# A change to a kernel

A Trainium2 kernel in raw Bass. Each change is traced through the code before it is run; then its result is given, and at the end why.

## The reference

~~~python
import numpy as np
import jax
import jax.numpy as jnp
def _softmax(x, axis=-1):
    return jax.nn.softmax(x, axis=axis)
def _gelu(x):
    return jax.nn.gelu(x, approximate=True)
def _silu(x):
    return jax.nn.silu(x)
def _sigmoid(x):
    return jax.nn.sigmoid(x)
def _layernorm(x, axis=-1, eps=1e-05):
    m = jnp.mean(x, axis=axis, keepdims=True)
    v = jnp.var(x, axis=axis, keepdims=True)
    return (x - m) / jnp.sqrt(v + eps)
def _scatter_add(tgt, idx, src, axis=0):
    return tgt.at[idx].add(src)
def _segment_sum(src, seg, n):
    return jax.ops.segment_sum(src, seg, n)
kernel_name = 'mk_adaln_d1_jaxref_r4_b2df3d'
def setup_inputs(seed: int=0):
    np.random.seed(seed)
    _w = jnp.asarray
    def _L0_attn_setup():
        import jax, jax.numpy as jnp
        import numpy as np
        EMBED = 256
        HEADS = 16
        HEAD_DIM = EMBED // HEADS
        RANK = 8
        ALPHA = 16
        SCALE_LORA = ALPHA / RANK
        def _lora_linear(x, W, b, A, B):
            return x @ W.T + b + SCALE_LORA * (x @ A.T @ B.T)
        key = jax.random.key(seed)
        ks = jax.random.split(key, 17)
        d = {'x': jax.random.normal(ks[0], (2, 512, EMBED), dtype=jnp.float32)}
        names = ['q', 'k', 'v', 'o']
        i = 1
        for n in names:
            d[f'W{n}'] = jax.random.normal(ks[i], (EMBED, EMBED), dtype=jnp.float32) * 0.02
            i += 1
            d[f'b{n}'] = jnp.zeros((EMBED,), dtype=jnp.float32)
            d[f'A{n}'] = jax.random.normal(ks[i], (RANK, EMBED), dtype=jnp.float32) * 0.02
            i += 1
            d[f'B{n}'] = jax.random.normal(ks[i], (EMBED, RANK), dtype=jnp.float32) * 0.02
            i += 1
        return d
    _L0_attn_in = _L0_attn_setup()
    def _L0_ffn_setup():
        import jax, jax.numpy as jnp
        import numpy as np
        B, S, H, F, E = (1, 512, 256, 512, 8)
        def _swiglu(x, wg, wu, wd):
            return jax.nn.silu(x @ wg.T) * (x @ wu.T) @ wd.T
        key = jax.random.key(seed)
        ks = jax.random.split(key, 8)
        sc = 1.0 / np.sqrt(H)
        scf = 1.0 / np.sqrt(F)
        return {'hidden_states': jax.random.normal(ks[0], (B, S, H), jnp.float32), 'gate_w': jax.random.normal(ks[1], (E, H), jnp.float32) * sc, 'shared_gate': jax.random.normal(ks[2], (F, H), jnp.float32) * sc, 'shared_up': jax.random.normal(ks[3], (F, H), jnp.float32) * sc, 'shared_down': jax.random.normal(ks[4], (H, F), jnp.float32) * scf, 'r_gate': jax.random.normal(ks[5], (E, F, H), jnp.float32) * sc, 'r_up': jax.random.normal(ks[6], (E, F, H), jnp.float32) * sc, 'r_down': jax.random.normal(ks[7], (E, H, F), jnp.float32) * scf}
    _L0_ffn_in = _L0_ffn_setup()
    _L0_c = _w((lambda *s: np.random.randn(*s).astype(np.float32) * 0.05)(2, 256))
    _L0_wmod = _w((lambda *s: np.random.randn(*s).astype(np.float32) * 0.05)(256, 6 * 256) * 256 ** (-0.5))
    _d = {'L0_attn_x': _L0_attn_in['x'], 'L0_attn_Wq': _L0_attn_in['Wq'], 'L0_attn_bq': _L0_attn_in['bq'], 'L0_attn_Aq': _L0_attn_in['Aq'], 'L0_attn_Bq': _L0_attn_in['Bq'], 'L0_attn_Wk': _L0_attn_in['Wk'], 'L0_attn_bk': _L0_attn_in['bk'], 'L0_attn_Ak': _L0_attn_in['Ak'], 'L0_attn_Bk': _L0_attn_in['Bk'], 'L0_attn_Wv': _L0_attn_in['Wv'], 'L0_attn_bv': _L0_attn_in['bv'], 'L0_attn_Av': _L0_attn_in['Av'], 'L0_attn_Bv': _L0_attn_in['Bv'], 'L0_attn_Wo': _L0_attn_in['Wo'], 'L0_attn_bo': _L0_attn_in['bo'], 'L0_attn_Ao': _L0_attn_in['Ao'], 'L0_attn_Bo': _L0_attn_in['Bo'], 'L0_ffn_gate_w': _L0_ffn_in['gate_w'], 'L0_ffn_shared_gate': _L0_ffn_in['shared_gate'], 'L0_ffn_shared_up': _L0_ffn_in['shared_up'], 'L0_ffn_shared_down': _L0_ffn_in['shared_down'], 'L0_ffn_r_gate': _L0_ffn_in['r_gate'], 'L0_ffn_r_up': _L0_ffn_in['r_up'], 'L0_ffn_r_down': _L0_ffn_in['r_down'], 'L0_c': _L0_c, 'L0_wmod': _L0_wmod}
    _x0 = _d['L0_attn_x']
    _d['L0_attn_x'] = jax.random.normal(jax.random.fold_in(jax.random.key(seed), 1), (2, 2048, 256), dtype=_x0.dtype)
    del _x0
    return _d
def reference(L0_attn_x, L0_attn_Wq, L0_attn_bq, L0_attn_Aq, L0_attn_Bq, L0_attn_Wk, L0_attn_bk, L0_attn_Ak, L0_attn_Bk, L0_attn_Wv, L0_attn_bv, L0_attn_Av, L0_attn_Bv, L0_attn_Wo, L0_attn_bo, L0_attn_Ao, L0_attn_Bo, L0_ffn_gate_w, L0_ffn_shared_gate, L0_ffn_shared_up, L0_ffn_shared_down, L0_ffn_r_gate, L0_ffn_r_up, L0_ffn_r_down, L0_c, L0_wmod):
    def _L0_attn_ref(x, Wq, bq, Aq, Bq, Wk, bk, Ak, Bk, Wv, bv, Av, Bv, Wo, bo, Ao, Bo):
        import jax, jax.numpy as jnp
        import numpy as np
        EMBED = 256
        HEADS = 16
        HEAD_DIM = EMBED // HEADS
        RANK = 8
        ALPHA = 16
        SCALE_LORA = ALPHA / RANK
        def _lora_linear(x, W, b, A, B):
            return x @ W.T + b + SCALE_LORA * (x @ A.T @ B.T)
        N, S, _ = x.shape
        Q = _lora_linear(x, Wq, bq, Aq, Bq).reshape(N, S, HEADS, HEAD_DIM)
        K = _lora_linear(x, Wk, bk, Ak, Bk).reshape(N, S, HEADS, HEAD_DIM)
        V = _lora_linear(x, Wv, bv, Av, Bv).reshape(N, S, HEADS, HEAD_DIM)
        energy = jnp.einsum('nqhd,nkhd->nhqk', Q, K) / jnp.sqrt(jnp.float32(HEAD_DIM))
        attn = jax.nn.softmax(energy, axis=-1)
        out = jnp.einsum('nhqk,nkhd->nqhd', attn, V).reshape(N, S, EMBED)
        return _lora_linear(out, Wo, bo, Ao, Bo)
    def _L0_ffn_ref(hidden_states, gate_w, shared_gate, shared_up, shared_down, r_gate, r_up, r_down):
        import jax, jax.numpy as jnp
        import numpy as np
        B, S, H, F, E = (1, 512, 256, 512, 8)
        def _swiglu(x, wg, wu, wd):
            return jax.nn.silu(x @ wg.T) * (x @ wu.T) @ wd.T
        b, s, h = hidden_states.shape
        x = hidden_states.reshape(-1, h)
        shared_out = _swiglu(x, shared_gate, shared_up, shared_down)
        logits = x @ gate_w.T
        top_id = jnp.argmax(logits, axis=-1)
        score = jax.nn.sigmoid(jnp.max(logits, axis=-1))
        xs = x * score[:, None]
        def body(acc, ws):
            wg, wu, wd, e = ws
            xe = jnp.where((top_id == e)[:, None], xs, 0.0)
            return (acc + _swiglu(xe, wg, wu, wd), None)
        acc0 = jnp.zeros_like(x)
        routed_out, _ = jax.lax.scan(body, acc0, (r_gate, r_up, r_down, jnp.arange(E)))
        return (shared_out + routed_out).reshape(b, s, h)
    x = L0_attn_x
    mod = (_silu(L0_c) @ L0_wmod).reshape(L0_c.shape[0], 6, 1, -1)
    sa, ca, ga, sb, cb, gb = (mod[:, 0], mod[:, 1], mod[:, 2], mod[:, 3], mod[:, 4], mod[:, 5])
    ga = (2 * (ga >= 0) - 1) * jnp.maximum(jnp.abs(ga), 0.25)
    gb = (2 * (gb >= 0) - 1) * jnp.maximum(jnp.abs(gb), 0.25)
    h = _layernorm(x, axis=-1) * (1 + ca) + sa
    x = x + ga * _L0_attn_ref(h, L0_attn_Wq, L0_attn_bq, L0_attn_Aq, L0_attn_Bq, L0_attn_Wk, L0_attn_bk, L0_attn_Ak, L0_attn_Bk, L0_attn_Wv, L0_attn_bv, L0_attn_Av, L0_attn_Bv, L0_attn_Wo, L0_attn_bo, L0_attn_Ao, L0_attn_Bo)
    h = _layernorm(x, axis=-1) * (1 + cb) + sb
    x = x + gb * _L0_ffn_ref(h, L0_ffn_gate_w, L0_ffn_shared_gate, L0_ffn_shared_up, L0_ffn_shared_down, L0_ffn_r_gate, L0_ffn_r_up, L0_ffn_r_down)
    return x
_drawn_inputs = setup_inputs
def setup_inputs(seed=0):
    import zlib
    import numpy as np
    out = dict(_drawn_inputs(seed))
    spreads = {'L0_attn_bq': (0.0, 0.8),
     'L0_attn_bk': (0.0, 2.0),
     'L0_attn_bv': (0.0, 0.755),
     'L0_attn_bo': (0.0, 0.758)}
    factors = {'L0_attn_Wq': 8.0,
     'L0_attn_Aq': 8.0,
     'L0_attn_Bq': 8.0,
     'L0_attn_Wk': 8.0,
     'L0_attn_Ak': 8.0,
     'L0_attn_Bk': 8.0,
     'L0_attn_Wv': 8.0,
     'L0_attn_Av': 8.0,
     'L0_attn_Bv': 8.0,
     'L0_attn_Wo': 6.094,
     'L0_attn_Ao': 8.0,
     'L0_attn_Bo': 8.0}
    for name, (base, spread) in spreads.items():
        noise = np.random.default_rng([zlib.crc32(name.encode()), seed]).standard_normal(out[name].shape)
        drawn = base * np.exp(spread * noise) if base else spread * noise
        out[name] = jnp.asarray(drawn.astype(out[name].dtype))
    for name, factor in factors.items():
        out[name] = (out[name] * factor).astype(out[name].dtype)
    return out
~~~

## The kernel

This version passes the check below. Parts that the changes do not touch are left out, as marked.

~~~python
from contextlib import ExitStack
import numpy as np
import concourse.bass as bass
from concourse import mybir
F32 = mybir.dt.float32
BF16 = mybir.dt.bfloat16
U32 = mybir.dt.uint32
ALU = mybir.AluOpType
ACT = mybir.ActivationFunctionType
AX = mybir.AxisListType
P = 128
B, S, D = 2, 2048, 256
H, DH = 16, 16
R = 8
LORA_SCALE = 2.0
F, E = 512, 8
T = B * S
HALF = D // P
FC = F // P
CH = 512
NCH = T // CH
CPB = S // CH
TPC = CH // P
NT = T // P
KT = S // P
NH = B * H
NTILE = NT + E - 1
NSLOT = NTILE * P
ZERO = 3
EPS = 1e-5
AHEAD = 2
HROWS = 4 * DH
LROWS = 2 * DH
# ... lines 34 to 47 stand in the diff
def wait(eng, semaphore, n):
    if not isinstance(n, int) or n > 0:
        eng.wait_ge(semaphore, n)
class Region:
    def __init__(self, nc, start, end):
        self.nc, self.at, self.end = nc, start, end
    def __call__(self, name, shape, dt=F32):
        size = int(np.prod(shape[1:])) * (2 if dt == BF16 else 4)
        t = self.nc.alloc_sbuf_tensor_at(name, shape, dt, offset=self.at)
        self.at += -(-size // 32) * 32
        assert self.at <= self.end, name
        return t
class Steps:
    def __init__(self, eng, sem):
        self.eng, self.sem, self.count, self.loop = eng, sem, 0, None
    def __call__(self, ins):
        ins.then_inc(self.sem, 1)
        self.count += 1
        self.eng.wait_ge(self.sem, self.count if self.loop is None else self.loop + self.count)
    def turns(self, index, per):
        self.loop, self.first = index * per, self.count
# ... lines 69 to 74 stand in the diff
    with ExitStack() as ctx:
        def sem(name):
            return ctx.enter_context(nc.semaphore(name))
        ps = ctx.enter_context(nc.psum_tensor("ps", [P, 8, 512], F32))
        def scratch(name, shape, dt=F32):
            return nc.dram_tensor(name, shape, dt, kind="Internal").ap()
        qk_dram = scratch("qk_parts", (2, 3, B * D, S), BF16)
        o_dram = scratch("head_out", (NH, P, CH))
        rl_dram = scratch("inverse_sums", (NH * CPB, CH))
# ... lines 84 to 86 left out
        xs_dram = scratch("sorted_in", (NSLOT, XW))
        top = nc.sbuf_usable_end // 32 * 32
        queries_at = top - NB * 2 * 2 * HS
# ... lines 90 to 92 left out
        ident = held("ident", [P, P])
# ... lines 94 to 96 left out
        rowmod = held("rowmod", [P, B, 4, D])
# ... lines 98 to 102 left out
        zero_row = held("zero_row", [P, XW])
# ... lines 104 to 107 left out
        r = Region(nc, stage_at, experts_at)
        v_all = r("v_all", [P, NT, D])
        order = ((NH - 2) % NB, (NH - 3) % NB, (NH - 1) % NB)
        vs = {n: r(f"vs{n}", [P, KT, 32]) for n in order[:2]}
        k_high, k_low = {}, {}
        for n in order:
            k_high[n], k_low[n] = r(f"k_high{n}", [P, S], BF16), r(f"k_low{n}", [P, S], BF16)
        vs[order[2]] = r(f"vs{order[2]}", [P, KT, 32])
        mb = buffers("mb", [KT, 2, P], BF16, r, NB)
# ... lines 117 to 123 stand in the diff
        q_low = buffers("q_low", [P, HS], BF16, r, NB)
        r = Region(nc, experts_at, queries_at)
        cT = r("cT", [P, HALF, B])
# ... lines 127 to 136 left out
        gtmp_at = r.at
        x_t = buffers("x_t", [P, TPC, D], F32, r)
        xn = buffers("xn", [P, TPC, D], F32, r)
        hT = buffers("hT", [P, HALF, CH], F32, r)
        qf = buffers("qf", [P, CH], F32, r, UQ)
        parts = buffers("parts", [P, 3, CH], BF16, r, UQ)
# ... lines 143 to 148 stand in the diff
        loA = r("loA", [R, 4, D])
        loB = r("loB", [R, 4, D])
        r = Region(nc, experts_at, top)
        rgT = r("rgT", [P, E, HALF, F])
        ruT = r("ruT", [P, E, HALF, F])
        rdT = r("rdT", [P, E, FC, D])
        late_at = experts_at - 4 * (P + NT * E)
        r = Region(nc, late_at, experts_at)
        before = r("before", [P, P])
# ... lines 158 to 236 left out
        s_stack = [sem(f"s_stack{p}") for p in range(NB)]
        s_rows = sem("s_rows")
        s_ones = sem("s_ones")
# ... lines 240 to 245 stand in the diff
        s_exp_free = sem("s_exp_free")
        s_prob_free = sem("s_prob_free")
        s_head = sem("s_head")
        s_hstore = sem("s_hstore")
        s_expert = sem("s_expert")
        s_zero = sem("s_zero")
# ... lines 252 to 301 left out
        def hold(eng):
            eng.sem_inc(s_hold, 1)
# ... lines 304 to 307 left out
        rows = lambda dram, t, n: dram[bass.ds(t * P, n * P), :].rearrange("(t p) d -> p t d", p=P)
# ... lines 309 to 311 left out
        def moments(dve, step, g, u, nth):
            dve.wait_ge(s_x[u], 16 * (nth + 1))
# ... lines 314 to 320 left out
        def normalize(dve, step, g, u):
            dve.wait_ge(s_std, g + 1)
            step(dve.reciprocal(std[:], std[:]))
            wait(dve, s_xn_free, g - 1)
# ... lines 325 to 328 left out
        def setup_sync(sp):
            for dst, src in first_loads[:-1]:
                sp.dma_start(dst[:], src).then_inc(s_const, 16)
            sp.dma_start(wT[:], io["wT"]).then_inc(s_wT, 16)
            sp.dma_start(x_t[1][:], rows(io["x"], TPC, TPC)).then_inc(s_x[1], 16)
            dst, src = first_loads[-1]
            sp.dma_start(dst[:], src).then_inc(s_bv, 16)
            sp.wait_ge(s_norm, 1)
            sp.dma_start(x_t[0][:], rows(io["x"], 2 * TPC, TPC)).then_inc(s_x[0], 16)
            sp.dma_start(wmod[:, :, 512:], io["wmod"][:, :, 512:]).then_inc(s_wrow, 16)
        def setup_scalar(act):
            act.dma_start(x_t[0][:], rows(io["x"], 0, TPC)).then_inc(s_x[0], 16)
            act.dma_start(wmod[:, :, 0:512], io["wmod"][:, :, 0:512]).then_inc(s_wmod, 16)
# ... lines 342 to 360 left out
        def setup_vector(dve, step):
# ... lines 362 to 364 left out
            dve.sem_inc(s_eps, 1)
# ... lines 366 to 372 left out
            for m in range(4):
                dst = wqkv[:, m] if m < 3 else woT[:]
                w = dve.scalar_tensor_tensor(dst.rearrange("p k d -> p (k d)"), ps[:, 4 + m, :], LORA_SCALE,
                                             wT[:, m].rearrange("p k d -> p (k d)"), ALU.mult, ALU.add)
            w.then_inc(s_weff, 1)
            dve.wait_ge(s_mcol, 1)
            step(dve.tensor_copy(colmod[:].rearrange("p v k b -> p (v k b)"), ps[:, 2, 0:2 * HALF * B]))
            dve.tensor_scalar(colmod[:, 1], colmod[:, 1], 1.0, None, ALU.add).then_inc(s_colmod, 1)
            moments(dve, step, 1, 1, 0)
# ... lines 382 to 397 stand in the diff
        def project_sync(sp):
            def load(g, u):
                sp.dma_start(x_t[u][:], rows(io["x"], g * TPC, TPC)).then_inc(s_x[u], 16)
            def store(g, b, j):
                for o in range(UQ):
                    half = o % 2
                    sp.wait_ge(s_qf_free, UQ + UQ * g + o + 1)
                    dst = qk_dram[o // 2].rearrange("s (b c) t -> c s b t", b=B)
                    sp.dma_start(dst[half * P:(half + 1) * P, :, bass.ds(b, 1), bass.ds(j * CH, CH)].squeeze(2),
# ... lines 407 to 415 left out
            for o in range(UQ):
                sp.wait_ge(s_parts[o], 16 * (CPB + 1))
# ... lines 418 to 421 left out
            for dst, src in late_loads:
                sp.dma_start(dst[:], src).then_inc(s_late, 16)
            store(CPB + 1, 1, 1)
            stack(sp, (0, 2))
            for dst, name in ((wgT, "wgT"), (wuT, "wuT"), (wdT, "wdT")):
                sp.dma_start(dst[:], io[name]).then_inc(s_shared, 16)
            for g in range(CPB + 2, NCH):
                store(g, 1, g % CPB)
        BESIDE = {CPB: 2, CPB + 1: 8, CPB + 2: 11, CPB + 3: PAIRS - 21}
        def units_beside(g):
            if g not in BESIDE:
                return iter(()), [0] * 7
            first = sum(n for c, n in BESIDE.items() if c < g)
            n = BESIDE[g]
            share = [0, 0, 0, 0, 0, 0, n] if g == CPB else [n * (i + 1) // 7 - n * i // 7 for i in range(7)]
# ... lines 437 to 443 stand in the diff
                for k in range(HALF):
                    for t in range(TPC):
                        mm = pe.transpose(ps[:, k, t * P:(t + 1) * P], xn[u][:, t, k * P:(k + 1) * P], ident[:])
# ... lines 447 to 461 left out
            def chunk(g, u):
                static = isinstance(g, int)
                units, share = units_beside(g if static else None)
# ... lines 465 to 481 left out
        def project_scalar(act):
            act.sem_inc(s_qbank_free, AHEAD)
            for o in range(UQ):
                act.sem_inc(s_parts[o], 16)
            act.wait_ge(s_colmod, 1)
            def modulate(g, u, b):
                act.wait_ge(s_xn_free, g + 1)
                wait(act, s_v, 1 + 2 * (g - 1))
# ... lines 490 to 493 left out
            def take(g, o):
                bank, scale = 2 + o % 2, 0.25 if o < 2 else 1.0
# ... lines 496 to 501 left out
            def middle(g, o):
                act.wait_ge(s_rest, UQ * g + o + 1)
                act.copy(parts[o][:, 1, :], rest[o][:]).then_inc(s_mid, 1)
# ... lines 505 to 518 left out
            with act.Fori(0, CPB // 2) as i:
                for u in range(2):
                    chunk(2 * i + u, u, (2 * i + u + 1) // CPB, True, True)
            for g in range(CPB, NCH):
                chunk(g, g % 2, 1, g + 1 < NCH, g + 2 < NCH)
# ... lines 524 to 530 stand in the diff
                                  ps[:, 7, :].rearrange("p (c d) -> p c d", d=D),
                                  bv_row[:].unsqueeze(1).to_broadcast([P, 2, D]), ALU.add).then_inc(s_vbank_free, 1)
            def chunk(g, u, nth, more2):
                units, share = units_beside(g if isinstance(g, int) else None)
# ... lines 535 to 541 stand in the diff
                v(g, 0)
                beside(3)
                if more2:
                    normalize(dve, step, g + 2, u)
# ... lines 546 to 548 left out
            with dve.Fori(0, CPB // 2) as i:
# ... lines 550 to 555 left out
        def project_gpsimd(pool, step):
# ... lines 557 to 561 left out
            pool.sem_inc(s_rows, 1)
            pool.sem_inc(s_qf_free, UQ)
            def remainder(g, o):
                pool.wait_ge(s_qbank_free, AHEAD + UQ * g + o + 1)
                pool.tensor_tensor(rest[o][:], qf[o][:], parts[o][:, 0, :], ALU.subtract).then_inc(s_rest, 1)
            def last_part(g, o):
                pool.wait_ge(s_mid, UQ * g + o + 1)
                pool.tensor_tensor(parts[o][:, 2, :], rest[o][:], parts[o][:, 1, :],
                                   ALU.subtract).then_inc(s_qf_free, 1)
# ... lines 571 to 579 left out
        num = lambda h: NB * h[0] + h[1]
        nth = lambda h: h[0] + h[1] // NB
        buf = lambda h: h[1] % NB
        plus = lambda h, k: (h[0], h[1] + k)
        def sum_halves(b):
            n, w = P // 2, CH // 2
            pairs = slice(b * n, (b + 1) * n)
# ... lines 587 to 593 left out
        def store_inverse(sp, b):
            sp.wait_ge(s_rl, b + 1)
            for src, pairs, cols in sum_halves(b):
                sp.dma_start(rl_dram[pairs, cols], src).then_inc(s_rlst, 16)
        def invert(dve, b):
            mine = sums[:, b * CH // 2:(b + 1) * CH // 2]
            dve.wait_ge(s_sums, 32 * (b + 1))
            dve.reciprocal(mine, mine).then_inc(s_rl, 1)
        def stack(sp, h):
            p = buf(h)
            mine = bass.ds(num(h) * DH, DH)
            q_parts, k_parts = qk_dram[0], qk_dram[1]
            for u in range(2):
                first, cols = u * HROWS, slice(u * HS, (u + 1) * HS)
                for part in range(2):
                    at = slice(first + part * 2 * DH, first + (part + 1) * 2 * DH)
                    sp.dma_start(q_high[p][at, :], q_parts[0:2, mine, cols]).then_inc(s_stack[p], 16)
                    sp.dma_start(k_high[p][at, :], k_parts[part:part + 1].to_broadcast([2, B * D, S])[:, mine, :]
                                 ).then_inc(s_stack[p], 16)
                for n, (q_part, k_part) in enumerate(((2, 0), (0, 2))):
                    at = slice(first + n * DH, first + (n + 1) * DH)
                    sp.dma_start(q_low[p][at, :], q_parts[q_part, mine, cols]).then_inc(s_stack[p], 16)
                    sp.dma_start(k_low[p][at, :], k_parts[k_part, mine, :]).then_inc(s_stack[p], 16)
# ... lines 617 to 625 stand in the diff
                        sp.dma_start(q_low[p][row:row + 1, :].rearrange("a (t c) -> a t c", t=HT),
                                     mb[p][u * HT:(u + 1) * HT, m, :]).then_inc(s_mrows[p], 16)
            def head_store(h):
                sp.wait_ge(s_head, num(h) + 1)
                sp.dma_start(o_dram[bass.ds(num(h), 1)].squeeze(0), head_out[:]).then_inc(s_hstore, 16)
            def turn(h, last):
                if last >= 2:
                    sp.wait_ge(s_score, 2 * KT * num(h))
# ... lines 634 to 640 stand in the diff
            maxima((0, 0))
            maxima((0, 1))
            for n in range(1, NH):
                turn((0, n), NH - 1 - n)
            sp.wait_ge(s_rlst, 32)
            sp.wait_ge(s_prob_free, AHEAD + KT * (NH - 1))
            merge_load(sp, 0, 0, 0, 0)
# ... lines 648 to 678 stand in the diff
            pe.wait_ge(s_vbank_free, 1 + 2 * NCH)
            def scores(h, kt, i):
                p = buf(h)
                if kt == 0 and i == 0:
                    pe.wait_ge(s_mrows[p], 64 * (nth(h) + 2))
                pe.wait_ge(s_exp_free, 2 * KT * num(h) + 2 * kt + i + 1)
                for n, (keys, queries) in enumerate(((k_high[p], q_high[p]), (k_low[p], q_low[p]))):
                    for u in range(2):
                        mine = slice(u * HROWS, u * HROWS + (LROWS + 2 if n else HROWS))
# ... lines 688 to 690 left out
            def weigh(h, kt):
                if kt == 0:
                    pe.wait_ge(s_vs, num(h) + 1)
                    pe.wait_ge(s_head, num(h))
                pe.wait_ge(s_exp_free, AHEAD + 2 * KT * num(h) + 2 * kt + 2)
# ... lines 696 to 698 left out
                mm.then_inc(s_prob_free, 1)
            def turn(h, after):
                for kt in range(1, KT + 1 if after else KT):
                    this = (h, kt) if kt < KT else (plus(h, 1), 0)
                    following = (h, kt + 1) if kt + 1 < KT else (plus(h, 1), kt + 1 - KT)
                    first, who = LEAD + 2 * (kt - 1), plus(h, 1)
                    if first >= PAIRS:
                        first, who = first - PAIRS, plus(h, 2)
                    beside = after >= (1 if who == plus(h, 1) else 2)
# ... lines 708 to 715 stand in the diff
                    if after or kt + 1 < KT:
                        scores(*following, 0)
                if not after:
                    weigh(h, KT - 1)
# ... lines 720 to 723 left out
            for n in range(2 * B):
                for k in range(HALF):
                    mm = pe.matmul(ps[:, n, :], cB[:, k, n // 2, :],
                                   wmod[:, k, (n % 2 + 1) * 512:(n % 2 + 2) * 512], start=(k == 0), stop=(k == 1))
                mm.then_inc(s_mrow, 1)
                for m in range(n * LEAD // 4, (n + 1) * LEAD // 4):
                    if m:
                        max_pair(pe, (0, 1), m)
            pe.wait_ge(s_mod, 4)
            scores((0, 0), 0, 0)
            scores((0, 0), 0, 1)
# ... lines 735 to 772 stand in the diff
            act.sem_inc(s_hstore, 16)
            def exps(n, kt):
                act.wait_ge(s_prob_free, KT * n + kt + 1)
                for half in range(2):
                    act.wait_ge(s_score, 2 * KT * n + 2 * kt + half + 1)
                    act.activation(prob[:, kt % 2, :].rearrange("p (u c n) -> p u c n", u=2, c=2)[:, :, half, :],
                                   ps[:, 2 * half:2 * half + 2, :], ACT.Exp).then_inc(s_exp_free, 1)
            def head_copy(n):
# ... lines 781 to 795 stand in the diff
            pool.tensor_copy(zero_row[:, D:XW], tags[:, NT, :]).then_inc(s_ones, 1)
            pool.wait_ge(s_ones, 1)
            pool.wait_ge(s_vbank_free, 1 + 2 * NCH)
            def stage(h):
# ... lines 800 to 828 stand in the diff
            for k in range(HALF):
                heads = o_dram[bass.ds(b * H + k * (H // HALF), H // HALF)]
                rows_of = heads[:, bass.ds(32 * j, 32), :]
                sp.dma_start(o_in[u][:, k, :], rows_of[:, 0:DH, :]).then_inc(s_oin[u], 16)
                inv = rl_dram.rearrange("(n j) t -> n j t", j=CPB)[bass.ds(b * H + k * (H // HALF), H // HALF)]
                sp.dma_start(l_in[u][:, k, :], inv[:, bass.ds(j, 1), :].to_broadcast(
                    [H // HALF, DH, CH])).then_inc(s_oin[u], 16)
        def merge_load_x(sp, g, u):
            sp.dma_start(x_in[u][:], rows(io["x"], g * TPC, TPC)).then_inc(s_xin[u], 16)
        def merge_sync(sp):
            load = lambda *chunk: merge_load(sp, *chunk)
            def following(g, u, b, j):
                sp.wait_ge(s_op, g + 1)
                load(g + 2, u, b, j)
                sp.wait_ge(s_x1, g + 1)
                merge_load_x(sp, g + 2, u)
                store(g, u)
            def store(g, u):
                sp.wait_ge(s_x1, g + 1)
                sp.dma_start(rows(x1_dram, g * TPC, TPC), x1[u][:]).then_inc(s_x1st[u], 16)
            sp.wait_ge(s_head, NH)
# ... lines 850 to 853 left out
            sp.dma_start(before[:], io["before"]).then_inc(s_before, 16)
# ... lines 855 to 865 left out
        GATE_BANK = (4, 0)
        DOWN_BANK = (6, 2)
        RANK_BANK = 6
        def gate_up(pe, g, fc):
            bank = GATE_BANK[fc % 2]
# ... lines 871 to 876 left out
        def route_ranks(pe):
            pe.wait_ge(s_before, 16)
            pe.wait_ge(s_oh, 1)
            for k, counted in enumerate((before, ones)):
                mm = pe.matmul(ps[:, RANK_BANK, k * NT * E:(k + 1) * NT * E], counted[:],
                               onehot[:].rearrange("p t e -> p (t e)"), start=True, stop=True)
            mm.then_inc(s_rank, 1)
        OUT_BANK = (0, 5)
# ... lines 885 to 891 stand in the diff
                for t in range(TPC):
                    for k in range(HALF):
                        mm = pe.matmul(ps[:, OUT_BANK[u] + t // 2, t % 2 * D:(t % 2 + 1) * D],
# ... lines 895 to 925 left out
            pe.sem_inc(s_gu_free, AHEAD)
# ... lines 927 to 936 left out
        def merge_vector(dve, step):
            def divide(g, u, nth):
                dve.wait_ge(s_oin[u], 64 * (nth + 1))
                dve.tensor_tensor(o_in[u][:], o_in[u][:], l_in[u][:], ALU.mult).then_inc(s_on, 1)
            def residual(g, u, nth, b):
                dve.wait_ge(s_op, g + 1)
                dve.wait_ge(s_x1st[u], 16 * (nth + 1))
# ... lines 944 to 947 left out
                dve.tensor_tensor(x1[u][:], x1[u][:], x_in[u][:], ALU.add).then_inc(s_x1, 1)
# ... lines 949 to 956 left out
            def normalize2(g, u, nth):
                dve.wait_ge(s_std2, g + 1)
                step(dve.reciprocal(std2[:], std2[:]))
                wait(dve, s_h2_free, g - 1)
                dve.wait_ge(s_h2st[u], 16 * (nth + 1))
# ... lines 962 to 965 left out
            for u in range(2):
                dve.sem_inc(s_x1st[u], 16)
                dve.sem_inc(s_h2st[u], 16)
# ... lines 969 to 971 left out
            dve.wait_ge(s_hstore, 16 * (NH + 1))
# ... lines 973 to 988 left out
        def merge_gpsimd(pool, step):
            def bias(g, u, nth, b):
                pool.wait_ge(s_xin[u], 16 * (nth + 1))
                hold(pool)
                pool.tensor_tensor(x_in[u][:], x_in[u][:], gbo[:, bass.ds(b, 1), :].to_broadcast([P, TPC, D]),
                                   ALU.add).then_inc(s_xb, 1)
            def modulate(g, u, b):
# ... lines 996 to 1000 left out
                pool.tensor_tensor(h2[u][:], h2[u][:], rowmod[:, bass.ds(b, 1), 1, :].to_broadcast(
                    [P, TPC, D]), ALU.add).then_inc(s_h2, 1)
# ... lines 1003 to 1013 left out
        def merge_scalar(act):
            act.sem_inc(s_h2T, 1)
            act.sem_inc(s_lg, 1)
# ... lines 1017 to 1019 left out
            def take(g, u):
                act.wait_ge(s_h2, g + 1)
                act.dma_start(rows(h2_dram, g * TPC, TPC), h2[u][:]).then_inc(s_h2st[u], 16)
# ... lines 1023 to 1027 left out
            def take_logits(g):
                act.wait_ge(s_lgp, g + 1)
                act.copy(logits[:, bass.ds(TPC * g, TPC), :].rearrange("p t e -> p (t e)"),
                         ps[:, 7, 0:TPC * E]).then_inc(s_lg, 1)
# ... lines 1032 to 1052 left out
        def shared_hidden(dve, g, u, fc):
            dve.wait_ge(s_silu, FC * g + fc + 1)
            if fc == 0:
                wait(dve, s_y, g - 1)
            dve.tensor_tensor(hid[u][:, fc, :], sgate[fc % 2][:], ps[:, GATE_BANK[fc % 2] + 1, :],
                              ALU.mult).then_inc(s_gu_free, 1)
        def route_vector(dve, step):
# ... lines 1060 to 1085 left out
            need, p, q, at = (segs[:, k, :] for k in range(4))
# ... lines 1087 to 1104 left out
            dve.tensor_scalar(tile_e[:], tile_f[:], float(E - 1), None, ALU.min).then_inc(s_route, 1)
# ... lines 1106 to 1108 left out
        def shared_sync(sp):
# ... lines 1110 to 1113 left out
            def load(g, u):
                sp.dma_start(xr[u][:], rows(x1_dram, g * TPC, TPC)).then_inc(s_xr[u], 16)
            def token_rows(i, u):
                wait(sp, s_scat[u], 16 * i)
                sp.dma_start(sc_x[u][:, 0:D], h2_dram[bass.ds((NSC * i + u) * P, P), :]).then_inc(s_scx[u], 16)
# ... lines 1119 to 1122 left out
            def store(g, u):
                sp.wait_ge(s_x2, g + 2)
                sp.dma_start(rows(x2_dram, g * TPC, TPC), xr[u][:]).then_inc(s_x2st[u], 16)
# ... lines 1126 to 1140 left out
        def scatter_gpsimd(pool, step):
            pool.wait_ge(s_route, 1)
            pool.wait_ge(s_sig, 1)
            pool.wait_ge(s_zero, 16 * (NTILE // ZERO + 1))
# ... lines 1145 to 1157 left out
        def shared_tensor(pe):
            def down(g, u):
                pe.wait_ge(s_gu_free, AHEAD + FC * (g + 1))
# ... lines 1161 to 1188 left out
        def shared_vector(dve, step):
# ... lines 1190 to 1192 left out
            def residual(g, u, nth, b):
# ... lines 1194 to 1197 left out
                dve.wait_ge(s_xr[u], 16 * (nth + 1))
                dve.tensor_tensor(xr[u][:], xr[u][:], ymod[:], ALU.add).then_inc(s_x2, 1)
                dve.wait_ge(s_x2, g + 2)
            dve.sem_inc(s_x2, 1)
# ... lines 1202 to 1216 left out
        def turns(eng, turn, lead, step=None):
# ... lines 1218 to 1232 left out
        def routed_load(sp, k):
            u = tbuf(k)
            wait(sp, s_xs_free, tnum(k) - NX + 1)
            wait(sp, s_sel, tnum(k) - NX + 1)
            sp.dma_start(xs[u][:], xs_dram[bass.ds(tnum(k) * P, P), :]).then_inc(s_xs[u], 16)
# ... lines 1238 to 1245 left out
        def routed_tensor(pe):
            pe.wait_ge(s_expert, 48 * E)
            def turn_in(k):
                pe.wait_ge(s_xsc, tnum(k) + 1)
                wait(pe, s_xsT, tnum(k))
# ... lines 1251 to 1261 left out
            def turn_hidden(k):
                u = pair(k)
                pe.wait_ge(s_ehid, tnum(k) + 1)
                wait(pe, s_ehT, tnum(k))
# ... lines 1266 to 1313 left out
        def routed_vector(dve, step, last_residual):
# ... lines 1315 to 1335 left out
            def index(k):
                u = tbuf(k)
                wait(dve, s_ost[u], 16 * tnth(k))
                dve.tensor_copy(cix[u][:], xs[u][:, D + 1:D + 2]).then_inc(s_ix, 1)
# ... lines 1340 to 1434 left out
def laid_out(a):
# ... lines 1436 to 1440 left out
    at = lambda n: a["L0_attn_" + n]
# ... lines 1442 to 1466 left out
def kernel(**inputs):
# ... lines 1468 to 1470 left out
    arrays, io = {}, {}
    for name, a in laid_out({k: np.asarray(v) for k, v in inputs.items()}).items():
        a = np.ascontiguousarray(a)
        arrays["in_" + name] = a
        io[name] = nc.dram_tensor("in_" + name, a.shape, mybir.dt.from_np(a.dtype), kind="ExternalInput").ap()
# ... lines 1476 to 1479 left out
~~~

## The check

Each version is built for the chip and then run in the instruction-level simulator with its race detector on. The run must end, and the outputs must be finite and agree with the reference within bounds. A version can fail by a data race, a semaphore race, a deadlock, NaN or inf, wrong values, a read of memory that it has not written, or a refusal by the build. The simulator fills memory that was never written with NaN and refuses most reads of bytes that still belong to an earlier tile.

## Change 1, to the kernel above

~~~diff
--- before.py
+++ after.py
@@ -34,14 +34,17 @@
 HT = KT // 2
 HS = S // 2
 PAIRS = HT * CPB
-LEAD = 10
+LEAD = 12
 UNITS = 2 * PAIRS
 STACK = 16 * 16
 UQ = 2 * D // P
 TAGS = 4
 XW = D + TAGS
-MAXIMA = UNITS + 1
 RING = 3
+TURN_AT = 2
+FOLDS = 3
+FOLDED = 64
+COPIED = (3, 7, 13, 17, 23, 27)
 NSC = 4
 NX = 4
 NB = 3
@@ -69,6 +72,32 @@
     def close(self, trips, per):
         assert self.count == self.first + per, (self.count, self.first, per)
         self.count, self.loop = self.first + trips * per, None
+class Ring:
+    def __init__(self):
+        self.place, self.released = {}, []
+        count = {"dve": 0, "act": 0}
+        for n in range(NH + 1):
+            for m in range(PAIRS if n < NH else 0):
+                for u in range(2):
+                    self.add((n, m, u), "act" if copied(n, m) and u else "dve", count)
+                if n and m == TURN_AT:
+                    self.add((n - 1, "turned"), "dve", count)
+        self.add((NH - 1, "turned"), "dve", count)
+        self.total = count
+    def add(self, what, engine, count):
+        self.place[what] = len(self.released)
+        count[engine] += 1
+        self.released.append((engine, count[engine]))
+    def bank(self, what):
+        return 4 + self.place[what] % RING
+    def made(self, what):
+        return self.place[what] + 1
+    def taken(self, what):
+        return self.released[self.place[what]][1]
+def copied(n, m):
+    return n > 0 and m in COPIED
+def fold_number(n, m):
+    return (n - 1) * len(COPIED) + COPIED.index(m)
 def buffers(name, shape, dt, region, n=2):
     return [region(f"{name}{i}", shape, dt) for i in range(n)]
 def block_kernel(nc, io, out):
@@ -117,7 +146,7 @@
         head_out = r("head_out_sb", [P, CH])
         prob_at = r.at
         prob = r("prob", [P, 2, S])
-        mx = r("mx", [P, KT, CPB])
+        mx = buffers("mx", [P, KT, CPB], F32, r)
         mneg = r("mneg", [P, KT])
         r = Region(nc, queries_at, top)
         q_high = buffers("q_high", [P, HS], BF16, r, NB)
@@ -143,6 +172,9 @@
         stats = r("stats", [P, TPC, 6])
         mv = r("mv", [P, TPC, 2])
         std = r("std", [P, TPC])
+        r = Region(nc, r.at, queries_at)
+        taken = buffers("taken", [P, CH], F32, r, FOLDS)
+        folded = buffers("folded", [P, len(COPIED) // 2, 2, FOLDED], F32, r)
         gtmp = Region(nc, gtmp_at, queries_at)("gtmp", [P, 2, B, 2, D])
         r = Region(nc, prob_at, experts_at)
         rest = buffers("rest", [P, CH], F32, r, UQ)
@@ -240,6 +272,9 @@
         s_vs = sem("s_vs")
         s_max = sem("s_max")
         s_ring = sem("s_ring")
+        s_copied = sem("s_copied")
+        s_fold = sem("s_fold")
+        s_unfold = sem("s_unfold")
         s_neg = sem("s_neg")
         s_mrows = [sem(f"s_mrows{p}") for p in range(NB)]
         s_score = sem("s_score")
@@ -382,16 +417,17 @@
             normalize(dve, step, 1, 1)
             dve.wait_ge(s_csilu, 1)
             dve.tensor_copy(cB[:], cS[:].unsqueeze(3).to_broadcast([P, HALF, B, P])).then_inc(s_crow, 1)
-        def gates(pool, step):
+        def scale_modulation(pool, step):
             pool.wait_ge(s_mod, 4)
             step(pool.tensor_scalar(rowmod[:, :, 2, :], rowmod[:, :, 2, :], 1.0, None, ALU.add))
-            for v in (0, 3):
-                g, mag, sign = rowmod[:, :, v, :], gtmp[:, 0, :, v // 3, :], gtmp[:, 1, :, v // 3, :]
-                step(pool.tensor_scalar(sign, g, 0.0, 2.0, ALU.is_ge, ALU.mult))
-                step(pool.tensor_scalar(sign, sign, -1.0, None, ALU.add))
-                step(pool.tensor_tensor(mag, sign, g, ALU.mult))
-                step(pool.tensor_scalar(mag, mag, 0.25, None, ALU.max))
-                step(pool.tensor_tensor(g, sign, mag, ALU.mult))
+        def gate(pool, step, v):
+            g, mag, sign = rowmod[:, :, v, :], gtmp[:, 0, :, v // 3, :], gtmp[:, 1, :, v // 3, :]
+            step(pool.tensor_scalar(sign, g, 0.0, 2.0, ALU.is_ge, ALU.mult))
+            step(pool.tensor_scalar(sign, sign, -1.0, None, ALU.add))
+            step(pool.tensor_tensor(mag, sign, g, ALU.mult))
+            step(pool.tensor_scalar(mag, mag, 0.25, None, ALU.max))
+            step(pool.tensor_tensor(g, sign, mag, ALU.mult))
+        def gate_bias(pool):
             pool.tensor_tensor(gbo[:], rowmod[:, :, 0, :], bo_row[:].unsqueeze(1).to_broadcast([P, B, D]),
                                ALU.mult).then_inc(s_gates, 1)
             pool.wait_ge(s_gates, 1)
@@ -437,7 +473,6 @@
             return iter(range(first, first + n)), share
         def project_tensor(pe):
             pe.sem_inc(s_v, 1)
-            pe.sem_inc(s_max, 1)
             def turn(g, u):
                 pe.wait_ge(s_norm, g + 1)
                 wait(pe, s_hT, g)
@@ -524,7 +559,6 @@
         def project_vector(dve, step):
             dve.sem_inc(s_vbank_free, 1)
             dve.wait_ge(s_bv, 16)
-            dve.sem_inc(s_ring, 1)
             def v(g, half):
                 dve.wait_ge(s_v, 2 * g + half + 2)
                 dve.tensor_tensor(v_all[:, bass.ds(TPC * g + 2 * half, 2), :],
@@ -535,7 +569,7 @@
                 def beside(*steps):
                     for s in steps:
                         for _ in range(share[s]):
-                            reduce_pair(dve, step, (0, 0), next(units))
+                            reduce_pair(dve, (0, 0), next(units))
                 if more2:
                     moments(dve, step, g + 2, u, nth + 1)
                 beside(0, 1, 2)
@@ -617,9 +651,9 @@
         def attend_sync(sp):
             for o in range(UQ):
                 sp.wait_ge(s_parts[o], 16 * (NCH + 1))
-            def maxima(h, last=False):
+            def maxima(h):
                 p = buf(h)
-                sp.wait_ge(s_ring, MAXIMA * (num(h) + 1) + (1 if last else 2))
+                sp.wait_ge(s_ring, ring.taken((num(h), "turned")))
                 for u in range(2):
                     for m in range(2):
                         row = u * HROWS + LROWS + m
@@ -634,7 +668,7 @@
                     stack(sp, plus(h, 2))
                 head_store(plus(h, -1))
                 if last >= 1:
-                    maxima(plus(h, 1), last == 1)
+                    maxima(plus(h, 1))
                 if last == 1:
                     fetch_sums(sp, 0)
                     store_inverse(sp, 0)
@@ -648,31 +682,26 @@
             merge_load_x(sp, 0, 0)
             merge_load(sp, 1, 1, 0, 1)
             head_store((0, NH - 1))
-        item = lambda k: k + (k > 0)
-        first_head = lambda h: isinstance(h[0], int) and num(h) == 0
-        ring_bank = lambda k: 4 + item(k) % RING
-        TURNED_BANK = 4 + 1
+        ring = Ring()
+        def ring_place(pe, what):
+            at = ring.place[what]
+            if at >= RING:
+                engine, n = ring.released[at - RING]
+                pe.wait_ge(s_ring if engine == "dve" else s_copied, n)
+            return ps[:, ring.bank(what), :]
         def max_pair(pe, h, m):
-            p, t, c = buf(h), m // CPB, m % CPB
-            def unit(u):
+            p, n, t, c = buf(h), num(h), m // CPB, m % CPB
+            if m == 0:
+                pe.wait_ge(s_stack[p], STACK * (nth(h) + 1))
+            banks = [ring_place(pe, (n, m, u)) for u in range(2)]
+            for u in range(2):
                 mine = slice(u * HROWS, (u + 1) * HROWS)
-                pe.matmul(ps[:, ring_bank(2 * m + u), :], q_high[p][mine, t * P:(t + 1) * P],
+                pe.matmul(banks[u], q_high[p][mine, t * P:(t + 1) * P],
                           k_high[p][mine, c * CH:(c + 1) * CH], start=True, stop=True).then_inc(s_max, 1)
-            if m:
-                pe.wait_ge(s_ring, MAXIMA * num(h) + item(2 * m + 1) - RING + 1)
-                unit(0)
-                unit(1)
-                return
-            pe.wait_ge(s_stack[p], STACK * (nth(h) + 1))
-            if not first_head(h):
-                pe.wait_ge(s_ring, MAXIMA * num(h) - 1)
-            unit(0)
-            if not first_head(h):
-                turn_maxima(pe, plus(h, -1))
-            unit(1)
         def turn_maxima(pe, h):
+            bank = ring_place(pe, (num(h), "turned"))
             pe.wait_ge(s_neg, num(h) + 1)
-            pe.transpose(ps[0:KT, TURNED_BANK, 0:P], mneg[:, :], ident[:]).then_inc(s_max, 1)
+            pe.transpose(bank[0:KT, 0:P], mneg[:, :], ident[:]).then_inc(s_max, 1)
         def attend_tensor(pe):
             pe.sem_inc(s_prob_free, AHEAD)
             pe.wait_ge(s_qbank_free, AHEAD + UQ * NCH)
@@ -708,8 +737,8 @@
                     scores(*this, 1)
                     if beside:
                         max_pair(pe, who, first)
-                    elif first == 0 and after == 1:
-                        turn_maxima(pe, plus(h, 1))
+                    if first == TURN_AT and num(who) > 1 and num(who) <= NH:
+                        turn_maxima(pe, plus(who, -1))
                     weigh(h, kt - 1)
                     if beside:
                         max_pair(pe, who, first + 1)
@@ -735,38 +764,43 @@
             scores((0, 0), 1, 0)
             for n in range(NH):
                 turn((0, n), min(NH - 1 - n, 2))
-        def reduce_pair(dve, step, h, m):
-            t, c = m // CPB, m % CPB
-            for u in range(2):
-                k = 2 * m + u
-                if k == 1 and not first_head(h):
-                    turned_maxima(dve, step, plus(h, -1))
-                dve.wait_ge(s_max, 2 if first_head(h) and k == 0 else MAXIMA * num(h) + item(k) + 1)
+        def reduce_pair(dve, h, m):
+            n, t, c = num(h), m // CPB, m % CPB
+            for u in range(1 if copied(n, m) else 2):
+                what = (n, m, u)
                 at = u * HT + t
-                dve.tensor_reduce(mx[:, at, c:c + 1], ps[:, ring_bank(k), :], AX.X, ALU.max).then_inc(s_ring, 1)
-        def turned_maxima(dve, step, h, last=False):
-            dve.wait_ge(s_max, MAXIMA * (num(h) + 1) + (1 if last else 2))
+                dve.wait_ge(s_max, ring.made(what))
+                dve.tensor_reduce(mx[n % 2][:, at, c:c + 1], ps[:, ring.bank(what), :], AX.X,
+                                  ALU.max).then_inc(s_ring, 1)
+        def turned_maxima(dve, step, h):
+            what = (num(h), "turned")
+            dve.wait_ge(s_max, ring.made(what))
             dve.wait_ge(s_mrows[buf(h)], 64 * (nth(h) + 1))
-            turned = ps[0:KT, TURNED_BANK, 0:P]
+            turned = ps[0:KT, ring.bank(what), 0:P]
             step(dve.tensor_copy(mb[buf(h)][:, 0, :], turned))
             dve.tensor_tensor(mb[buf(h)][:, 1, :], turned, mb[buf(h)][:, 0, :],
                               ALU.subtract).then_inc(s_ring, 1)
         def attend_vector(dve, step):
-            def head(h, pairs=range(1, PAIRS), last=False):
-                for m in pairs:
-                    reduce_pair(dve, step, h, m)
-                dve.wait_ge(s_ring, MAXIMA * (num(h) + 1))
-                dve.tensor_reduce(mneg[:], mx[:], AX.X, ALU.max, negate=True).then_inc(s_neg, 1)
-                if last:
-                    turned_maxima(dve, step, h, last)
-                else:
-                    dve.wait_ge(s_neg, num(h) + 1)
-                    reduce_pair(dve, step, plus(h, 1), 0)
+            def negate(n):
+                if n:
+                    dve.wait_ge(s_fold, n * len(COPIED))
+                    rows = mx[n % 2][:].rearrange("p t c -> p (t c)")[:, UNITS // 2:UNITS // 2 + 30]
+                    dve.tensor_reduce(rows.rearrange("p (i k) -> p i k", k=10)[:, :, 3:8:4], folded[n % 2][:], AX.X,
+                                      ALU.max).then_inc(s_unfold, 1)
+                    dve.wait_ge(s_unfold, n)
+                dve.wait_ge(s_ring, ring.taken((n, PAIRS - 1, 0 if copied(n, PAIRS - 1) else 1)))
+                dve.tensor_reduce(mneg[:], mx[n % 2][:], AX.X, ALU.max, negate=True).then_inc(s_neg, 1)
             for p in range(NB):
                 dve.sem_inc(s_mrows[p], 64)
-            head((0, 0), pairs=())
             for n in range(1, NH):
-                head((0, n), last=n == NH - 1)
+                for m in range(PAIRS):
+                    reduce_pair(dve, (0, n), m)
+                    if m == 0:
+                        negate(n - 1)
+                    if m == TURN_AT:
+                        turned_maxima(dve, step, (0, n - 1))
+            negate(NH - 1)
+            turned_maxima(dve, step, (0, NH - 1))
             invert(dve, 0)
         def attend_scalar(act):
             act.sem_inc(s_exp_free, AHEAD)
@@ -781,15 +815,28 @@
                 act.wait_ge(s_prob_free, AHEAD + KT * (n + 1))
                 act.wait_ge(s_hstore, 16 * (n + 1))
                 act.copy(head_out[:], ps[:, 7, :]).then_inc(s_head, 1)
+            def take_maxima(n, m):
+                if n >= NH or not copied(n, m):
+                    return
+                k = fold_number(n, m)
+                wait(act, s_fold, k - FOLDS + 1)
+                act.wait_ge(s_max, ring.made((n, m, 1)))
+                act.copy(taken[k % FOLDS][:], ps[:, ring.bank((n, m, 1)), :]).then_inc(s_copied, 1)
             for c in range(4):
                 act.wait_ge(s_mrow, c + 1)
                 act.copy(rowmod[:].rearrange("p b v d -> p (b v d)")[:, c * 512:(c + 1) * 512],
                          ps[:, c, :]).then_inc(s_mod, 1)
+                for m in range(c * LEAD // 4, (c + 1) * LEAD // 4):
+                    take_maxima(1, m)
             for n in range(NH):
                 for kt in range(KT):
                     exps(n, kt)
                     if n and kt == 0:
                         head_copy(n - 1)
+                    before_now = PAIRS * (n + 1) + LEAD + 2 * (kt - 1)
+                    if n or kt:
+                        for ahead in range(2):
+                            take_maxima((before_now + ahead) // PAIRS, (before_now + ahead) % PAIRS)
             head_copy(NH - 1)
         def attend_gpsimd(pool, step):
             pool.wait_ge(s_late, 16 * len(late_loads))
@@ -800,29 +847,56 @@
                 n = num(h)
                 pool.tensor_copy(vs[buf(h)][:, :, 0:DH],
                                  v_all[:, bass.ds(n // H * KT, KT), bass.ds(n % H * DH, DH)]).then_inc(s_vs, 1)
+            padded = xs_dram.rearrange("(n p) d -> p n d", p=P)
+            def zero(piece):
+                pool.dma_start(padded[:, bass.ds(piece * ZERO, ZERO), :],
+                               zero_row[:].unsqueeze(1).to_broadcast([P, ZERO, XW])).then_inc(s_zero, 16)
+            def fold(n, m):
+                k = fold_number(n, m)
+                rows, j = taken[k % FOLDS], COPIED.index(m)
+                pool.wait_ge(s_copied, k + 1)
+                w = CH // 2
+                while w >= FOLDED:
+                    a, b = rows[:, 0:w], rows[:, w:2 * w]
+                    step(pool.tensor_tensor(a, a, b, ALU.subtract))
+                    step(pool.tensor_scalar(a, a, 3.0e38, 0.0, ALU.min, ALU.max))
+                    if w > FOLDED:
+                        step(pool.tensor_tensor(a, a, b, ALU.add))
+                    w //= 2
+                wait(pool, s_unfold, n - 2)
+                pool.tensor_tensor(folded[n % 2][:, j // 2, j % 2, :], a, b, ALU.add).then_inc(s_fold, 1)
+            def following(n):
+                pool.wait_ge(s_prob_free, AHEAD + KT * (n - 1))
+                stage((0, n + 1))
+                i, u = divmod(n + 1 - NB, NB)
+                if i < E and u < 2:
+                    dst, name = ((rgT, "rgT"), (ruT, "ruT"))[u]
+                    pool.dma_start(dst[:, bass.ds(i, 1)], io[name][:, bass.ds(i, 1)]).then_inc(s_expert, 16)
+                elif i < E:
+                    zero(i)
+                else:
+                    zero(n + 1 - NB * (E + 1) + E)
             for n in range(NB):
                 stage((0, n))
             for o in range(UQ):
                 pool.wait_ge(s_parts[o], 16 * (NCH + 1))
-            gates(pool, step)
-            padded = xs_dram.rearrange("(n p) d -> p n d", p=P)
-            def zero(piece):
-                pool.dma_start(padded[:, bass.ds(piece * ZERO, ZERO), :],
-                               zero_row[:].unsqueeze(1).to_broadcast([P, ZERO, XW])).then_inc(s_zero, 16)
             pool.dma_start(x2_dram[T:T + P, :], zero_row[:, 0:D]).then_inc(s_zero, 16)
-            with pool.Fori(0, E) as i:
-                for u in range(NB):
-                    pool.wait_ge(s_prob_free, AHEAD + KT * (NB * i + u + 1))
-                    stage((i, NB + u))
-                    if u < 2:
-                        dst, name = ((rgT, "rgT"), (ruT, "ruT"))[u]
-                        pool.dma_start(dst[:, bass.ds(i, 1)], io[name][:, bass.ds(i, 1)]).then_inc(s_expert, 16)
-                zero(i)
-            for n in range(NB * (E + 1), NH):
-                pool.wait_ge(s_prob_free, AHEAD + KT * (n - NB + 1))
-                stage((0, n))
-                zero(n - NB * (E + 1) + E)
+            scale_modulation(pool, step)
+            for m in COPIED:
+                fold(1, m)
+                if m == COPIED[1]:
+                    gate(pool, step, 0)
+                if m == COPIED[5]:
+                    gate(pool, step, 3)
+            for n in range(2, NH):
+                for m in COPIED:
+                    fold(n, m)
+                    if n == 2 and m == COPIED[0]:
+                        gate_bias(pool)
+                    if m == COPIED[1] and n + 1 < NH:
+                        following(n)
             pool.wait_ge(s_exp_free, AHEAD + 2 * KT * NH)
+            pool.wait_ge(s_fold, (NH - 1) * len(COPIED))
             for e in range(E):
                 pool.dma_start(rdT[:, e:e + 1], io["rdT"][:, e:e + 1]).then_inc(s_expert, 16)
         def merge_load(sp, g, u, b, j):
@@ -885,7 +959,8 @@
         def merge_tensor(pe):
             pe.wait_ge(s_late, 16 * len(late_loads))
             pe.wait_ge(s_exp_free, AHEAD + 2 * KT * NH)
-            pe.wait_ge(s_ring, MAXIMA * NH + 1)
+            pe.wait_ge(s_ring, ring.total["dve"])
+            pe.wait_ge(s_copied, ring.total["act"])
             def out_proj(g, u):
                 pe.wait_ge(s_on, g + 1)
                 wait(pe, s_x1, g - 1)
~~~

### Trace

1. The diff, hunk by hunk.
 - Constants: LEAD 10 to 12, MAXIMA removed, TURN_AT 2, FOLDS 3, FOLDED 64, COPIED of six pairs.
 - `Ring`, `copied`, `fold_number`: host-side numbering of uses of PSUM banks 4 to 6.
 - `mx` becomes two buffers; new SBUF `taken` (3 x 2048 B) and `folded` (2 x 1536 B); new semaphores s_copied, s_fold, s_unfold.
 - `gates` is split in three; the initial increments of s_max (PE) and s_ring (DVE) go; `reduce_pair` loses `step`.
 - `maxima` waits on `ring.taken`.
 - `max_pair`, `turn_maxima`, and the call in the PE `turn` are rewritten.
 - DVE `reduce_pair`, `turned_maxima`, `negate`; the ACT `take_maxima`; the Pool `fold`, `following`; totals in `merge_tensor`.

2. Constants by hand. KT = 16, HT = 8, CPB = 4, PAIRS = 32, UNITS = 64, NH = 32. Head 0 takes places 0 to 63. Head 1 takes 64 to 69 for m = 0, 1, 2; then `(0, "turned")` takes 70; (1,3,0) is 71, (1,3,1) is 72. Pair 3 has its u = 1 on ACT.

3. Fold arithmetic. Widths run 256, 128, 64. Each is min(max(a - b, 0), 3e38) + b, which is max(a, b) up to rounding. At w = 64 the add is the last instruction, into `folded`. Every earlier op goes through `step`, which waits. A slot of `taken` is reused after `wait(act, s_fold, k - FOLDS + 1)`: for k = 3 that is 1, so fold 0 has read slot 0. This closes.

4. Unfold indices. Unit u = 1 of pair m belongs at flat column (8 + t) * 4 + c = 32 + m. `rows` is columns 32 to 61, split three by ten, and `3:8:4` picks 3 and 7 in each: 3, 7, 13, 17, 23, 27. These equal COPIED, and the output [P,3,2] matches `folded` reduced over 64. `dve.wait_ge(s_unfold, n)` precedes the read of `mx`. `wait(pool, s_unfold, n - 2)` guards `folded[n % 2]`. For n = 3 the value 1 means head 1's unfold has finished, which is the right one.

5. mneg has one buffer. `negate(n)` runs after `turned_maxima(n-1)`, which waits for the transpose that read mneg. The overwrite is therefore ordered, provided that each transpose exists.

6. Does the PE issue every place of the Ring? Head 0's pairs come from the projection, through `max_pair(pe, (0, 0), ...)`. Head 1's first pairs come from the loop over `range(n * LEAD // 4, (n + 1) * LEAD // 4)`, with n = 0 giving m = 1, 2 and n = 1 giving 3, 4, 5. Pair 0 of head 1 must be in the left-out lines before it. The loop body is printed and outside every hunk: `if m: max_pair(pe, (0, 1), m)`. It holds no call of `turn_maxima`.

7. The old `max_pair` issued the transpose itself at m = 0: `turn_maxima(pe, plus(h, -1))`. The new one does not. The remaining call is in `turn`: `if first == TURN_AT and num(who) > 1 and num(who) <= NH`. There first = 12 + 2(kt - 1); it is 12 at kt = 1, 30 at kt = 10, then 0 at kt = 11 and 2 at kt = 12, with who = h + 2. For n = 0 that is who = 2, so head 1 is turned. For n = 30 who = 32, so head 31 is turned; n = 31 gives who = 33 and nothing. Heads 1 to 31 are turned, and head 0 never is.

8. Could left-out lines 720 to 723 hold it? They are unchanged: the hunk offsets are +29 on both sides of them (708 to 737, 735 to 764). In the old version `max_pair` for (0, 1), m = 0 already did head 0's turn, and a second one would have broken the old count of 65 per head. They also stand before pairs 1 and 2, so a call there would not fit place 70. Head 0's transpose is absent.

9. First effect. After (1,2,1), s_max = 70. DVE waits in `turned_maxima` for `ring.made((0,"turned"))` = 71. PE goes on to (1,3): place 71 needs place 68 released (s_ring 69), place 72 needs 69 (s_ring 70). Both come from DVE's pairs before the turn. PE issues both, s_max = 71 then 72. DVE's wait is met by the wrong matmul, and DVE copies rows 0 to 15 of bank 4 + 70 % 3 = 5. That bank holds place 67, the scores of (1,1,1), finite and written. Its content goes into `mb[0]` as head 0's negated maxima.

10. Is that read a race? The next write to bank 5 is place 73, which waits for place 70's release, s_ring 71, given by that very DVE instruction. The DVE read is ordered after place 67, whose matmul is earlier than the one waited for. No race arises here.

11. Does the lag of one stop the ring at once? Before a pair at places X, X+1, s_max is X - 1. The pair needs place X - 2 released, whose `made` is X - 1. So it is met exactly. For (1,4), X = 73: s_max is 72, and (1,3,0) waits for 72. ACT's (1,3,1) waits for 73, which the first matmul of (1,4) brings; (1,5) needs it next. A later turned place X needs X - 3. The ring therefore keeps moving, each reader one matmul late, for the whole of attention.

12. The end. Total places are 32 * 64 + 32 = 2080, with `(31, "turned")` at place 2079. DVE waits for `s_max` 2080. PE issues 2048 matmuls and 31 transposes, and the initial `pe.sem_inc(s_max, 1)` was deleted, so s_max stops at 2079. DVE's last `turned_maxima` waits for ever. `ring.taken((31,"turned"))` never comes, so `maxima` for head 31 stays on SP, the scores of head 31 wait on s_mrows, and `merge_tensor` never passes `ring.total["dve"]`.

13. Could inf come earlier? Head 0's exponent gets raw scores in place of negated maxima. Its values are random and may exceed fp32's exp range, about 88, so an inf in `prob` is possible; it depends on the data, and s_exp_free still counts. The hang does not depend on data.

14. Remaining places. Pool `following(n)` waits AHEAD + KT(n - 1) and stages head n + 1 for n = 2 to 30, which covers heads 3 to 31. `zero` pieces run 0 to 7, then n + 1 - 19 from n = 26: 8 to 12, 13 in all, matching NTILE // ZERO = 39 // 3. Space for `taken` and `folded` cannot be totalled from the printed lines.

15. Weighing. The transpose of head 0's maxima has lost its only call. The certain result is one missing s_max increment and a final wait for 2080 against 2079. The garbage in head 0 is met earlier in time but does not itself stop a run unless it overflows. The forecast is a deadlock, with inf as the alternative.

Verdict before the run: it deadlocks (chance of passing: 4 in 100).

### Result

The version produced NaN or inf.

~~~text
NonfiniteError: dt.float32@ps_set:[[4096, 128], [1, 1024]]_acted has 54 nonfinite elements, 0.04119873046875%
~~~

## Trying a fix

Steps 7 and 8 name the fault, head 0's lost transpose, and step 13 the symptom: the message's row pitch 4096 and width 1024 fit `ACT.Exp` over two banks of `ps`, with 54 results nonfinite. The transpose must fill place 70, directly after pair 2 of head 1.

~~~diff
--- before.py
+++ after.py
@@ -759,4 +759,6 @@
                     if m:
                         max_pair(pe, (0, 1), m)
+                    if m == TURN_AT:
+                        turn_maxima(pe, (0, 0))
             pe.wait_ge(s_mod, 4)
             scores((0, 0), 0, 0)
~~~

The transpose brings `s_max` to 71 before pair 3 and to 2080 at the end, so each reader waits for its own matmul. Its wait for `s_neg` 1 closes, since `negate(0)` needs only head 0 and pair 0 of head 1, issued earlier. The remaining risk is a later fault hidden so far, such as expert loads over `taken` or `folded`, or a left-out line; the printed counts agree, so a pass is expected. Chance of passing: 87 in 100.

The patched version passed the check.

The pass bears out the missing call and shows no second fault. It does not show which head gave the inf; the patched version was not run on a chip. The patch cures the fault and gives up no part of the change: waiting for `negate(0)` is what the transpose needs. Calling `turn_maxima` for the previous head at the end of `max_pair` when `m == TURN_AT` and the head is not the first would also serve, untested, if the separate call for head 31 is kept, since no `max_pair` follows that head.

## Why change 1 failed

A count on `s_max` names a place only if the PE issues each place of `Ring` in order. Before the change `max_pair` kept this, calling `turn_maxima` at its m = 0 for each head after the first, from prologue and loop alike.

A chip would be harmed: the instruction is missing from the program, so the maxima are wrong and the later waits cannot all be met.

The trace in hindsight. Steps 7 to 9 found the cause, but step 15 ranked by certainty although by the code the wrong maxima reach the exp of head 0 and the hang would come only in the last head. Step 13 called inf "possible; it depends on the data" without sizing it. `setup_inputs` multiplies the q and k projection weights and LoRA factors by 8 and gives `L0_attn_bk` a spread of 2.0. Rough sums give a standard deviation near 3.5 for q, 4.0 for k, and 14 for a score after the 0.25 scale. Adding an unrelated raw score instead of minus the maximum makes about 20, so over the four million scores of one head some are likely to pass 88.

Step 12 also miscounts, and step 15 repeats its 2079. `s_max` cannot reach 2079. Before head 31's transpose it is 2078, while DVE's reduction of (31,31,1), place 2078, waits for 2079. The transpose itself waits for `s_neg` 32, which comes after that reduction. The cycle closes there, in `reduce_pair`, before DVE reaches `negate(NH - 1)` or the `turned_maxima` that the step named (not run).

To carry over. When a transpose is moved out of a helper shared by a prologue and a loop, check that each head still gets one, and if one is missing, compute what its reader finds. Where wrong maxima feed an exp, estimate the score size from the input scales before ranking a later hang first.
